# A change to a kernel

A Trainium2 kernel in raw Bass. Each change is traced through the code before it is run; then its result is given, and at the end why.

## The inputs

The reference program's inputs, by name, type and shape:

~~~text
x: float32 [100000, 128]
src: int32 [25000]
dst: int32 [25000]
L0_gnn_W1: float32 [256, 128]
L0_gnn_b1: float32 [128]
L0_gnn_W2: float32 [128, 128]
L0_gnn_b2: float32 [128]
L1_gnn_W1: float32 [128, 128]
L1_gnn_b1: float32 [128]
L1_gnn_W2: float32 [128, 128]
L1_gnn_b2: float32 [128]
L1_gnn_Wres: float32 [128, 128]
L1_gnn_bres: float32 [128]
~~~

## The kernel

This version passes the check below. Parts that the changes do not touch are left out, as marked.

~~~python
from contextlib import ExitStack
import concourse.bass as bass
from concourse import mybir
FP32 = mybir.dt.float32
BF16 = mybir.dt.bfloat16
FP16 = mybir.dt.float16
I32 = mybir.dt.int32
ALU = mybir.AluOpType
ACT = mybir.ActivationFunctionType
AX = mybir.AxisListType
P = 128
EPS = 1e-5
TILES = 4
ROWS = TILES * P
SLOTS = 4
BIG = 1 << 21
LOWEST = -3.0e38
PART = 512
def gnn_program(nc, x, src, dst, e_w1, e_b1, e_w2, e_b2, w1, b1, w2, b2, wres, bres, out):
    N, D = x.shape
    E = src.shape[0]
    UNITS = -(-N // ROWS)
    BODIES = UNITS // SLOTS
    assert UNITS == BODIES * SLOTS and N % 32 == 0 and (UNITS * ROWS - N) % TILES == 0
    GROUPS = -(-E // ROWS)
    OF_PARITY = [len(range(q, GROUPS, 2)) for q in range(2)]
    ETILES = GROUPS * TILES
    FULL = E // P
    REST = E - FULL * P
    STEPS = GROUPS + 3
    HEAD = 8
    FIRST_A = HEAD + STEPS
    A_STEPS = 4
    A_UNITS = GROUPS // A_STEPS
    A_LAST = FIRST_A + A_UNITS
    BORDER = A_LAST + STEPS - GROUPS
    FIRST_B = BORDER + SLOTS
    FIRST_C = FIRST_B + STEPS
    SRC_FIRST = GROUPS
    LAST = BODIES - 1
    XD_SLOTS = 2 * SLOTS
    FLIGHT = 16
    EVEN = 16
    PART_ROWS = (FULL - P) // EVEN * EVEN
    EARLY = GROUPS // 2 + 1
    assert FIRST_C + SLOTS < UNITS and D == P and N <= PART * PART
    ctx = ExitStack()
    with ctx:
        def sb(name, shape, dt=FP32):
            return ctx.enter_context(nc.sbuf_tensor(name, shape, dt))
        def ps(name):
            return ctx.enter_context(nc.psum_tensor(name, [P, ROWS], FP32))
        def sem(name):
            return ctx.enter_context(nc.semaphore(name))
        def sems(name, n):
            return [sem(f"{name}{i}") for i in range(n)]
        x1e_table = nc.dram_tensor("x1e_table", [2 * GROUPS * ROWS, D], FP32, kind="Internal").ap()
        x1eT_spill = nc.dram_tensor("x1eT_spill", [P, GROUPS * ROWS], FP32, kind="Internal").ap()
        src_dram = nc.dram_tensor("src_dram", [ETILES, P], FP32, kind="Internal").ap()
        mask_dram = nc.dram_tensor("mask_dram", [2, ETILES, P], BF16, kind="Internal").ap()
        ident = sb("ident", [P, P])
        center = sb("center", [P, P])
        raw = sb("raw", [P, 6, P])
        W1A, W1B, EW2, W1R, W2R, RES = range(6)
        wd = sb("wd", [P, P])
        wc1 = sb("wc1", [P, P])
        wc2 = sb("wc2", [P, P])
        wcr = sb("wcr", [P, P])
        wtmp = sb("wtmp", [P, 3, P])
        bias_cols = sb("bias_cols", [P, 3])
        brow = sb("brow", [P, 3, P])
# ... lines 72 to 81 left out
        WHOLE = E // ROWS
        assert WHOLE % SLOTS == 0
        WHOLE_TILES = FULL - WHOLE * TILES
        LATE = WHOLE - SLOTS
# ... lines 86 to 109 left out
        zsT_sum = scanT
        sumT = xsT
        eh2T = ehT
        src_bc = sb("src_bc", [P, SLOTS, ROWS])
        steps = shared[:, 2:6, :].bitcast(FP16).rearrange("p n (h d) -> p n h d", h=2)
        match = sb("match", [P, 2, ROWS], FP16)
        deltas = sb("deltas", [P, 2, 2, P], FP16)
        first = sb("first", [P, 2])
        place_w = sb("place_w", [P, 4], FP16)
        row_number = sb("row_number", [P, 1], I32)
        src_value, valid = ehT[:, 0, 0:2 * P], ehT[:, 0, 2 * P:4 * P]
        int_parts = ehT[:, 1, :].bitcast(I32).rearrange("p (a n) -> p a n", a=2)
        parts = x1eT[:, 0, :].rearrange("p (a n) -> p a n", a=2)
        parts_above = x1eT[:, 1, :].rearrange("p (a n) -> p a n", a=2)
        places = shared[:, 0, 0:2 * ETILES].rearrange("p (n c) -> p n c", c=2)
        own_row, to_match = shared[:, 1, 0:ETILES], shared[:, 1, ETILES:2 * ETILES]
        psT = ps("psT")
        psH = ps("psH")
        psY = [ps("psY0"), ps("psY1")]
        psE = [ps(f"psE{i}") for i in range(4)]
        s_w = sem("weights_loaded")
        s_i = sem("indices_loaded")
        s_is = sem("src_indices_loaded")
        s_iz = sem("index_pads_written")
        s_last = sem("last_dst_loaded")
        s_c = sem("constants_built")
        s_turn = sem("scatter_turn")
        s_c2 = sem("center_built")
        s_dv = sem("setup_vector_steps")
        s_pe = sem("setup_tensor_steps")
        s_mst = sem("masks_stored")
        s_srcst = sem("src_values_stored")
        s_above = sem("parts_above_loaded")
        s_deltas = sem("deltas_built")
        s_place = sem("places_ready")
        s_rown = sem("row_numbers_written")
        s_own = sem("own_rows_written")
        src_loaded = sems("src_loaded", SLOTS)
        steps_done = sem("steps_done")
        cand_done = sem("cand_done")
        match_done = sem("match_done")
        pos_done = sem("pos_done")
        places_done = sem("places_done")
        x_loaded = sems("x_loaded", SLOTS)
        stored = sems("stored", SLOTS)
        bn1_done = sem("bn1_done")
        var1_done = sem("var1_done")
        x1_done = sem("x1_done")
        t_done = sem("t_done")
        xT_done = sem("xT_done")
        w1_done = sem("w1_done")
        hT_done = sem("hT_done")
        y_done = sem("y_done")
        var2_done = sem("var2_done")
        std_done = sem("std_done")
        rstd_done = sem("rstd_done")
        o_done = sem("o_done")
        landed = sems("indirect_landed", FLIGHT)
        mask_loaded = sems("mask_loaded", 2)
# ... lines 169 to 172 left out
        ehT_done = sem("ehT_done")
        m_done = sem("m_done")
        max_done = sem("max_done")
        zT_done = sem("zT_done")
        bt_done = sem("bt_done")
        ts_done = sem("ts_done")
        varz_done = sem("varz_done")
        bnx_done = sem("bnx_done")
        varx_done = sem("varx_done")
        stde_done = sem("stde_done")
        rstde_done = sem("rstde_done")
        x1e_done = sem("x1e_done")
        scaled_done = sem("scaled_done")
        xt_done = sem("xt_done")
        x1eT_done = sem("x1eT_done")
        spilled = sems("spilled", 2)
        tabled = sems("tabled", 2)
        own_tabled = sems("own_tabled", 2)
        maskb_loaded = sems("maskb_loaded", 2)
        x1eT_loaded = sems("x1eT_loaded", 2)
        zt_done = sem("zt_done")
        sum_done = sem("sum_done")
        hsum_done = sem("hsum_done")
        we_done = sem("we_done")
        eh2_done = sem("eh2_done")
        ye_done = sem("ye_done")
        vary_done = sem("vary_done")
        res_done = sem("res_done")
        SRC_IDX_STEP = 2
        WEIGHT_STEPS = SRC_IDX_STEP + 7
        SRC_STEP = WEIGHT_STEPS + 2
        SCAT_STEP = WEIGHT_STEPS + 4
        MASK_STEP = WEIGHT_STEPS + 6
        IDX_STEP = WEIGHT_STEPS + 7
        PARTS_STEP = IDX_STEP + 4
        SETUP_STEPS = PARTS_STEP + 1
        BODY_SHIFT = (SLOTS * ROWS).bit_length() - 1
        assert SLOTS * ROWS == 1 << BODY_SHIFT
        HALF = P * P
        A_ROWS, B_ROWS, Y_ROWS = slice(0, TILES), slice(TILES, 2 * TILES), slice(2 * TILES, 3 * TILES)
        def is_unit(n):
            return 0 <= n < UNITS
        def is_group(g):
            return 0 <= g < GROUPS
        def src_number(g):
            return TILES * (g + (SLOTS if g >= EARLY else 0))
        def dst_number(g):
            return TILES * (g + (EARLY if g < SLOTS else GROUPS))
        def z_number(g):
            return TILES * (2 * GROUPS + g)
        def scatter_number(g):
            return TILES * (3 * GROUPS + g)
        def await_landing(eng, n):
            eng.wait_ge(landed[n % FLIGHT], 16 * (n // FLIGHT + 1))
        def wait(eng, s, n):
            if n > 0:
                eng.wait_ge(s, n)
        def tiles(ap):
            return ap.rearrange("p (t d) -> p t d", t=TILES)
        def cut(t):
            return slice(t * P, (t + 1) * P)
        def xd_rows(g):
            return (src_bc if g // SLOTS % 2 else xd_early)[:, g % SLOTS, :]
        def group_rows(g):
            return edge_rows[:, g * ROWS:(g + 1) * ROWS]
        def joint(s):
            return slice(0 if s >= 2 else TILES, 2 * TILES if s <= GROUPS else TILES)
        def is_joint(s):
            return 1 <= s <= GROUPS + 1
        def roots_of(n, y=False):
            first = 0 if is_unit(n + 2) else TILES
            last = 3 * TILES if y else 2 * TILES if is_unit(n - 3) else TILES
            return slice(first, last)
        def walk(head, dense, lead_s, step_s, lead_a, step_a, lead_b, step_b, lead_b_early=False):
            for n in range(HEAD):
                head(n)
            lead_s()
            for s in range(STEPS):
                step_s(s, HEAD + s)
            lead_a()
            for s in range(GROUPS):
                step_a(s, FIRST_A + s // A_STEPS if s // A_STEPS < A_UNITS else None, s % A_STEPS)
            for s in range(GROUPS, STEPS):
                step_a(s, None, 0)
                dense(A_LAST + s - GROUPS)
            if lead_b_early:
                lead_b()
            for n in range(BORDER, FIRST_B):
                dense(n)
            if not lead_b_early:
                lead_b()
            for s in range(STEPS):
                step_b(s, FIRST_B + s)
            for n in range(FIRST_C, UNITS + 3):
                dense(n)
        block = ctx.enter_context(nc.Block(no_gpsimd_drain=True))
        @block.sync
        def _(sp):
            def rows_of(a, n):
                base = min(n * ROWS, N - ROWS)
                return a[base:base + ROWS, :].rearrange("(p r) d -> p (r d)", p=P)
            def load(n):
                if is_unit(n):
                    wait(sp, x1_done, n - SLOTS + 1)
                    sp.dma_start(x_in[:, n % SLOTS, :], rows_of(x, n)).then_inc(x_loaded[n % SLOTS], 16)
            def store(n):
                if is_unit(n):
                    wait(sp, o_done, n + 1)
                    own = slice((UNITS * ROWS - N) // TILES if n == UNITS - 1 else 0, P)
                    sp.dma_start(rows_of(out, n)[own, :], o_rows[own, n % SLOTS, :]).then_inc(stored[n % SLOTS], 16)
            def dense(n):
                load(n + SLOTS)
                store(n - 4)
                if n == UNITS + 2:
                    store(n - 3)
            def store_sources():
                sp.wait_ge(s_dv, SRC_STEP)
                for h in range(2):
                    rows = P if h == 0 else ETILES - P
                    sp.dma_start(src_dram[h * P:h * P + rows, :], src_value[0:rows, cut(h)]).then_inc(s_srcst, 16)
            def store_masks():
                sp.wait_ge(s_dv, MASK_STEP)
                for m in range(2):
                    for h in range(2):
                        rows = P if h == 0 else ETILES - P
                        sp.dma_start(mask_dram[m, h * P:h * P + rows, :], mask_rows[0:rows, m, h, :]).then_inc(s_mst, 16)
            def load_parts_above():
                sp.wait_ge(s_dv, PARTS_STEP)
                sp.dma_start(parts_above[EVEN:P, :, :], parts[EVEN - 1:P - 1, :, :]).then_inc(s_above, 16)
                sp.dma_start(parts_above[1:EVEN, :, :], parts[0:EVEN - 1, :, :]).then_inc(s_above, 16)
                sp.dma_start(parts_above[0:1, :, P:2 * P], parts[P - 1:P, :, 0:P]).then_inc(s_above, 16)
            def head(n):
                dense(n)
                if n == 2:
                    store_sources()
                if n == 4:
                    store_masks()
                if n == 5:
                    load_parts_above()
            def feed_s(g):
                if is_group(g):
                    wait(sp, match_done, g - 3)
                    sp.dma_start(src_bc[:, g % SLOTS, :], src_dram.rearrange("t e -> (t e)")[g * ROWS:(g + 1) * ROWS]
                                 .unsqueeze(0).broadcast_to([P, ROWS])).then_inc(src_loaded[g % SLOTS], 16)
            def lead_s():
                sp.wait_ge(s_srcst, 32)
                feed_s(0)
                feed_s(1)
            def step_s(s, n):
                dense(n)
                feed_s(s + 2)
            def load_mask(g):
                if is_group(g):
                    wait(sp, max_done, g - 1)
                    sp.dma_start(mask[:, g % 2, :], mask_dram[0].rearrange("t e -> (t e)")[g * ROWS:(g + 1) * ROWS]
                                 .unsqueeze(0).broadcast_to([P, ROWS])).then_inc(mask_loaded[g % 2], 16)
            def store_x1e(g):
                if is_group(g):
                    wait(sp, x1e_done, g + 1)
                    sp.dma_start(x1e_table[g * ROWS:(g + 1) * ROWS, :].rearrange("(t p) d -> p t d", p=P),
                                 tiles(x1e_rows[:, g % 2, :])).then_inc(tabled[g % 2], 16)
            def store_own(g):
                if is_group(g):
                    at = (GROUPS + g) * ROWS
                    wait(sp, scaled_done, g + 1)
                    sp.dma_start(x1e_table[at:at + ROWS, :].rearrange("(t p) d -> p t d", p=P),
                                 tiles(group_rows(g))).then_inc(own_tabled[g % 2], 16)
            def spill(g):
                if is_group(g):
                    wait(sp, x1eT_done, g + 1)
                    sp.dma_start(x1eT_spill[:, g * ROWS:(g + 1) * ROWS], x1eT[:, g % 2, :]).then_inc(spilled[g % 2], 16)
            def lead_a():
                sp.wait_ge(match_done, GROUPS)
                sp.wait_ge(s_mst, 64)
                load_mask(0)
            def step_a(s, n, h):
                if n is not None and h == 0:
                    dense(n)
                spill(s - 2)
                store_own(s - 2)
                store_x1e(s - 2)
                load_mask(s + 1)
            def feed_b(g):
                if is_group(g):
                    wait(sp, sum_done, g - 1)
                    sp.dma_start(mask[:, g % 2, :], mask_dram[1].rearrange("t e -> (t e)")[g * ROWS:(g + 1) * ROWS]
                                 .unsqueeze(0).broadcast_to([P, ROWS])).then_inc(maskb_loaded[g % 2], 16)
                    wait(sp, ye_done, g - 1)
                    sp.dma_start(x1eT[:, g % 2, :], x1eT_spill[:, g * ROWS:(g + 1) * ROWS]).then_inc(x1eT_loaded[g % 2], 16)
            def lead_b():
                for q in range(2):
                    sp.wait_ge(spilled[q], 16 * OF_PARITY[q])
                sp.wait_ge(max_done, GROUPS)
                feed_b(0)
            def step_b(s, n):
                dense(n)
                feed_b(s + 1)
            def load_second(to, a, done):
                rows = a.rearrange("(j p) -> j p", p=P)
                sp.dma_start(to[0:PART_ROWS, :], rows[0:PART_ROWS, :]).then_inc(done, 16)
                sp.dma_start(to[PART_ROWS:FULL - P, :], rows[PART_ROWS:FULL - P, :]).then_inc(done, 16)
            def load_indices(n, a, done):
                sp.dma_start(idx_in[:, n, 0, :], a[0:HALF].rearrange("(j p) -> j p", p=P)).then_inc(done, 16)
                load_second(idx_in[:, n, 1, :], a[HALF:FULL * P], done)
                sp.dma_start(idx_in[FULL - P:FULL - P + 1, n, 1, 0:REST],
                             a[FULL * P:E].rearrange("(j p) -> j p", j=1)).then_inc(done, 16)
# ... lines 379 to 398 left out
            sp.dma_start(last_dst[0:1, WHOLE:WHOLE + WHOLE_TILES],
                         dst[WHOLE * ROWS:FULL * P].rearrange("(o g e) -> o g e", o=1, e=P)[:, :, P - 1],
                         allow_slow_non_contiguous=True).then_inc(s_last, 16)
            sp.dma_start(last_dst[0:1, 0:WHOLE], dst[0:WHOLE * ROWS].rearrange("(o g e) -> o g e", o=1, e=ROWS)[:, :, ROWS - 1],
                         allow_slow_non_contiguous=True).then_inc(s_last, 16)
            walk(head, dense, lead_s, step_s, lead_a, step_a, lead_b, step_b, lead_b_early=True)
            for k in range(SLOTS):
                sp.wait_ge(stored[k], 16 * BODIES)
        @block.gpsimd
        def _(pool):
            nc.gpsimd.memset(idx_in[:, 0, :, :], 0).then_inc(s_iz, 1)
            nc.gpsimd.memset(ident[:, :], 0.0)
            nc.gpsimd.memset(center[:, :], -1.0 / P).then_inc(s_c2, 1)
            nc.gpsimd.memset(idx_in[:, 1, :, :], 0)
            nc.gpsimd.memset(idx_in[:, 2, :, :], BIG)
            nc.gpsimd.memset(idx_in[:, 3:5, :, :], -1).then_inc(s_iz, 1)
            pool.wait_ge(s_c2, 1)
            nc.gpsimd.affine_select(out=ident[:, :], in_=ident[:, :], compare_op=ALU.not_equal, fill=1.0,
                                    base=0, pattern=[[-1, P]], channel_multiplier=1)
            nc.gpsimd.affine_select(out=center[:, :], in_=center[:, :], compare_op=ALU.not_equal, fill=1.0 - 1.0 / P,
                                    base=0, pattern=[[-1, P]], channel_multiplier=1).then_inc(s_c, 1)
            nc.gpsimd.iota(row_number[:, :], pattern=[[0, 1]], base=0, channel_multiplier=1).then_inc(s_rown, 1)
            nc.gpsimd.iota(idx[:, 3, 0:ETILES], pattern=[[P, ETILES]], base=GROUPS * ROWS,
                           channel_multiplier=1).then_inc(s_own, 1)
            pool.wait_ge(s_dv, SRC_IDX_STEP)
            SRC, DST, SCAT, PLACE = range(4)
            limit = pool.alloc_register("last_row")
            pool.reg_mov(limit, N - 1)
            def gather(to, table, what, t, n):
                if n >= FLIGHT:
                    await_landing(pool, n - FLIGHT)
                nc.gpsimd.indirect_dma_start(to, None, table, bass.IndirectOffsetOnAxis(idx[:, what, t:t + 1], 0)).then_inc(landed[n % FLIGHT], 16)
            def scatter(table, frm, t, n):
                await_landing(pool, n - FLIGHT)
                nc.gpsimd.indirect_dma_start(table, bass.IndirectOffsetOnAxis(idx[:, SCAT, t:t + 1], 0), frm, None,
                                             bounds_check=limit, oob_is_err=False).then_inc(landed[n % FLIGHT], 16)
            def gather_src(g):
                for t in range(TILES):
                    gather(edge_rows[:, cut(g * TILES + t)], x, SRC, g * TILES + t, src_number(g) + t)
            def gather_dst(g):
                wait(pool, tx_done, g - XD_SLOTS + 1)
                for t in range(TILES):
                    gather(xd_rows(g)[:, cut(t)], x, DST, g * TILES + t, dst_number(g) + t)
            for g in range(SRC_FIRST):
                gather_src(g)
                if g == EARLY - 1:
                    pool.wait_ge(s_dv, IDX_STEP)
                    for d in range(SLOTS):
                        gather_dst(d)
# ... lines 448 to 457 left out
            def stores_needed(at):
                earlier = pool.value_load(stores_16[0:1, at:at + 1], min_val=0, max_val=16 * LAST)
                return pool.snap(earlier + 16)
            def await_stores(count):
                for k in range(SLOTS):
                    pool.wait_ge(stored[k], count)
                pool.nop().then_inc(s_turn, 1)
            def last_group_of(g):
                return g + SLOTS - 1 if g < LATE else g
            pool.wait_ge(s_dv, SETUP_STEPS)
            count = stores_needed(last_group_of(0))
            for g in range(WHOLE):
# ... lines 470 to 472 left out
                for t in range(TILES):
                    if t == TILES - 1 and (g % SLOTS == SLOTS - 1 or g >= LATE):
                        count = stores_needed(last_group_of(g + 1) if g + 1 < WHOLE else WHOLE)
                    scatter(out, edge_rows[:, cut(g * TILES + t)], g * TILES + t, scatter_number(g) + t)
            for g in range(WHOLE, GROUPS):
                pool.wait_ge(res_done, g + 1)
                for t in range(TILES):
                    await_stores(count if t < WHOLE_TILES else 16 * BODIES)
                    if t + 1 < WHOLE_TILES:
                        count = stores_needed(WHOLE + t + 1)
# ... lines 483 to 486 left out
        def _(dve):
            v = nc.vector
            step = [0]
            def link(ins):
                step[0] += 1
                ins.then_inc(s_dv, 1)
                dve.wait_ge(s_dv, step[0])
            def stats(bn, rows, done):
                for t in range(TILES):
                    last = v.bn_stats(bn[:, t, :], rows[:, cut(t)])
                last.then_inc(done, 1)
            def center_scale(to, rows, mv, rs, done):
                for t in range(TILES):
                    last = v.tensor_scalar(to[:, cut(t)], rows[:, cut(t)], mv[:, t, 0:1], rs[:, t:t + 1],
                                           ALU.subtract, ALU.mult)
                last.then_inc(done, 1)
            def norm1_stats(n):
                if is_unit(n):
                    dve.wait_ge(x_loaded[n % SLOTS], 16 * (n // SLOTS + 1))
                    stats(bn_a[:, n % 2, :, :], x_in[:, n % SLOTS, :], bn1_done)
            def norm1_var(n):
                if is_unit(n):
                    dve.wait_ge(bn1_done, n + 1)
                    for t in range(TILES):
                        last = v.bn_aggr(mv[:, (n - 2) % SLOTS, t, :], bn_a[:, n % 2, t, :])
                    last.then_inc(var1_done, 1)
            def recip(n, y=False):
                part = roots_of(n, y)
                dve.wait_ge(std_done, n + 3)
                v.reciprocal(rs[:, n % SLOTS, part], sd[:, n % SLOTS, part]).then_inc(rstd_done, 1)
            def norm1_scale(n):
                if is_unit(n):
                    slot = (n - 2) % SLOTS
                    dve.wait_ge(rstd_done, n + 1)
                    wait(dve, t_done, n - 1)
                    center_scale(x1[:, n % 2, :], x_in[:, n % SLOTS, :], mv[:, slot, A_ROWS, :], rs[:, slot, A_ROWS],
                                 x1_done)
            def finish(n):
                if is_unit(n):
                    slot = (n + 3) % SLOTS
                    dve.wait_ge(rstd_done, n + 6)
                    if n == FIRST_B - 3:
                        dve.wait_ge(o_done, n)
                    wait(dve, stored[n % SLOTS], 16 * (n // SLOTS))
                    v.tensor_tensor(tiles(o_rows[:, n % SLOTS, :]), tiles(psY[n % 2][:, :]),
                                    rs[:, slot, B_ROWS].unsqueeze(2).broadcast_to([P, TILES, P]),
                                    ALU.mult).then_inc(o_done, 1)
            def dense(n):
                if n > 0:
                    norm1_scale(n + 1)
                norm1_var(n + 2)
                norm1_stats(n + 3)
                recip(n)
                if n >= FIRST_B:
                    finish(n - 3)
            def compare(g):
                if is_group(g):
                    r = g % SLOTS
                    dve.wait_ge(src_loaded[r], 16 * (g // SLOTS + 1))
                    wait(dve, pos_done, g - SLOTS + 1)
                    v.tensor_scalar(steps[:, r, 0, :], src_bc[:, r, :], first[:, 0:1], None, ALU.is_ge)
                    v.tensor_scalar(steps[:, r, 1, :], src_bc[:, r, :], first[:, 1:2], None,
                                    ALU.is_ge).then_inc(steps_done, 1)
            def find(g):
                if is_group(g):
                    q = g % 2
                    dve.wait_ge(cand_done, g + 1)
                    wait(dve, pos_done, g - 1)
                    v.tensor_tensor(match[:, q, :], psE[q][:, :], src_bc[:, g % SLOTS, :],
                                    ALU.is_equal).then_inc(match_done, 1)
            def keep_places(g):
                if is_group(g):
                    dve.wait_ge(pos_done, g + 1)
                    v.tensor_copy(places[:, g * TILES:(g + 1) * TILES, :],
                                  psE[2 + g % 2][:, 0:2 * TILES]
                                  .rearrange("p (n c) -> p n c", c=2)).then_inc(places_done, 1)
            def lead_s():
                dve.wait_ge(s_above, 48)
                v.tensor_tensor(deltas[:, :, :, :].rearrange("p a h j -> p a (h j)"), parts, parts_above,
                                ALU.subtract).then_inc(s_deltas, 1)
            def step_s(s, n):
                compare(s)
                norm1_scale(n + 1)
                find(s - 2)
                norm1_var(n + 2)
                norm1_stats(n + 3)
                recip(n)
                keep_places(s - 3)
# ... lines 575 to 586 left out
            def copy_xs(g):
                if is_group(g):
                    dve.wait_ge(ts_done, g + 1)
                    wait(dve, eh_done, g - 1)
                    v.tensor_copy(xsT[:, g % 2, :], psE[0][:, :]).then_inc(xsT_done, 1)
            def xs_stats(g):
                if is_group(g):
                    for t in range(TILES):
                        await_landing(dve, src_number(g) + t)
                    stats(bn_x, group_rows(g), bnx_done)
            def xs_var(g):
                if is_group(g):
                    dve.wait_ge(bnx_done, g + 1)
                    for t in range(TILES):
                        last = v.bn_aggr(mv_e[:, (g + 1) % 2, TILES + t, :], bn_x[:, t, :])
                    last.then_inc(varx_done, 1)
            def both_recip(s):
                if is_joint(s):
                    part = joint(s)
                    dve.wait_ge(stde_done, s)
                    v.reciprocal(rs_e[:, s % 2, part], sd_e[:, s % 2, part]).then_inc(rstde_done, 1)
# ... lines 608 to 617 left out
            def segment_max(g):
                if is_group(g):
# ... lines 620 to 623 left out
                    v.tensor_tensor_scan(scanT[:, q, :], mask[:, q, :], psE[2][:, :],
                                         0.0 if g == 0 else scanT[:, 1 - q, ROWS - 1:ROWS],
                                         ALU.add, ALU.max).then_inc(max_done, 1)
            def residual0(g):
                if is_group(g):
                    q = g % 2
                    dve.wait_ge(max_done, g + 1)
                    dve.wait_ge(xdT_done, g + 1)
                    wait(dve, bt_done, g - 1)
                    v.scalar_tensor_tensor(out=zT[:, q, :], in0=scanT[:, q, :], scalar=bias_cols[:, 1:2],
                                           in1=xdT[:, q, :], op0=ALU.add, op1=ALU.add).then_inc(zT_done, 1)
            def step_a(s, n, h):
# ... lines 636 to 642 left out
                if n is not None:
                    if h == 0:
                        norm1_scale(n + 1)
                    if h == 1:
                        norm1_var(n + 2)
                    if h == 2:
                        norm1_stats(n + 3)
                    if h == A_STEPS - 1:
                        recip(n)
            def segment_sum(g):
                if is_group(g):
# ... lines 654 to 657 left out
                    v.tensor_tensor_scan(zsT_sum[:, q, :], mask[:, q, :], psE[0][:, :],
                                         0.0 if g == 0 else zsT_sum[:, 1 - q, ROWS - 1:ROWS],
                                         ALU.mult, ALU.add).then_inc(sum_done, 1)
            def add_dst(g):
                if is_group(g):
                    q = g % 2
                    dve.wait_ge(x1eT_loaded[q], 16 * (g // 2 + 1))
                    dve.wait_ge(sum_done, g + 1)
                    wait(dve, we_done, g - 1)
                    v.tensor_tensor(sumT[:, q, :], zsT_sum[:, q, :], x1eT[:, q, :], ALU.add).then_inc(hsum_done, 1)
            def lead_b():
                dve.wait_ge(eh_done, GROUPS)
            def step_b(s, n):
                norm1_scale(n + 1)
                norm1_var(n + 2)
                norm1_stats(n + 3)
                segment_sum(s)
                add_dst(s)
                recip(n, is_group(s - 2))
                finish(n - 3)
            v.memset(eps_col[:, :], EPS)
            v.memset(place_w[:, 1:2], 1.0)
            v.memset(place_w[:, 2:3], float(P))
            v.memset(place_w[:, 3:4], 0.0)
            v.memset(parts_above[0:1, :, 0:P], 0.0)
            dve.wait_ge(s_rown, 1)
            v.tensor_copy(place_w[:, 0:1], row_number[:, :])
            dve.wait_ge(s_is, 16 * 4)
            link(v.tensor_copy(idx_f[:, 0, :, :], idx_in[:, 0, :, :]))
            norm1_stats(0)
            norm1_var(0)
            dve.wait_ge(s_pe, 1)
            link(v.tensor_copy(idx[:, 0, :], psE[0][:, 0:2 * P]))
            assert step[0] == SRC_IDX_STEP
            norm1_stats(1)
            recip(-2)
            norm1_var(1)
            norm1_scale(0)
            recip(-1)
            dve.wait_ge(s_w, 16 * 11)
            dve.wait_ge(s_c, 1)
            v.tensor_tensor(wd[:, :], raw[:, W1A, :], raw[:, W1B, :], ALU.subtract)
            link(v.tensor_tensor(wtmp[:, 0, :], raw[:, RES, :], ident[:, :], ALU.add))
            norm1_scale(1)
            dve.wait_ge(s_pe, 2)
            v.tensor_copy(wc1[:, :], psE[2][:, 0:P])
            link(v.tensor_copy(wtmp[:, 1:3, :], psE[2][:, P:3 * P].rearrange("p (a b) -> p a b", a=2)))
            link(v.tensor_tensor(brow[:, 2, :], brow[:, 0, :], brow[:, 1, :], ALU.add))
            link(v.reduce_sum(bsum[:, 0:1], brow[:, 2, :], axis=AX.X))
            link(v.tensor_scalar(bsum[:, 1:2], bsum[:, 0:1], 1.0 / P, None, ALU.mult))
            link(v.tensor_scalar(brow[:, 2, :], brow[:, 2, :], bsum[:, 1:2], None, ALU.subtract))
            dve.wait_ge(s_pe, 3)
            v.tensor_copy(wc2[:, :], psE[3][:, P:2 * P])
            link(v.scalar_tensor_tensor(out=wcr[:, :], in0=brow[:, 2, :], scalar=1.0 / P, in1=psE[3][:, 0:P],
                                        op0=ALU.mult, op1=ALU.add))
            assert step[0] == WEIGHT_STEPS
            norm1_stats(2)
            def set_sources():
                dve.wait_ge(s_i, 16 * 18)
                link(v.tensor_copy(idx_f[:, 1:5, :, :], idx_in[:, 1:5, :, :]))
                v.tensor_scalar(first[:, :], idx_f[:, 2, :, 0], 1.0 / PART, 1.0, ALU.mult, ALU.add)
                link(v.tensor_scalar(src_value, idx_f[:, 0, :, :].rearrange("p h e -> p (h e)"), 1.0 / PART, 1.0,
                                     ALU.mult, ALU.add))
                assert step[0] == SRC_STEP
            def set_scatters():
                link(v.tensor_tensor(same[:, :, :], idx_f[:, 1, :, :], idx_f[:, 3, :, :], ALU.is_equal))
                link(v.scalar_tensor_tensor(out=idx_f[:, 2, :, :], in0=same[:, :, :], scalar=float(BIG),
                                            in1=idx_f[:, 2, :, :], op0=ALU.mult, op1=ALU.add))
                assert step[0] == SCAT_STEP
            def set_masks():
                link(v.tensor_tensor(same[:, :, :], idx_f[:, 1, :, :], idx_f[:, 4, :, :], ALU.is_equal))
                v.tensor_scalar(mask_rows[:, 0, :, :], same[:, :, :], 1.0, -LOWEST, ALU.subtract, ALU.mult)
                link(v.tensor_copy(mask_rows[:, 1, :, :], same[:, :, :]))
                assert step[0] == MASK_STEP
            def set_indices():
                dve.wait_ge(s_pe, 4)
                v.tensor_copy(idx[:, 1, :], psE[1][:, 0:2 * P])
                link(v.tensor_copy(idx[:, 2, :], psE[1][:, 2 * P:4 * P]))
                assert step[0] == IDX_STEP
            def set_parts():
                dst_in = idx_in[:, 2, :, :].rearrange("p h e -> p (h e)")
                v.tensor_scalar(int_parts[:, 0, :], dst_in, PART.bit_length() - 1, None, ALU.arith_shift_right)
                link(v.tensor_scalar(int_parts[:, 1, :], dst_in, PART - 1, None, ALU.bitwise_and))
                link(v.tensor_copy(parts, int_parts))
                link(v.tensor_scalar(valid, idx_f[:, 2, :, :].rearrange("p h e -> p (h e)"), float(BIG), None, ALU.is_lt))
                v.scalar_tensor_tensor(out=parts[:, 0, :], in0=parts[:, 0, :], scalar=1.0, in1=valid,
                                       op0=ALU.add, op1=ALU.mult)
                link(v.scalar_tensor_tensor(out=parts[:, 1, :], in0=parts[:, 1, :], scalar=1.0 / PART, in1=valid,
                                            op0=ALU.mult, op1=ALU.mult))
                assert step[0] == PARTS_STEP
            def set_stores():
                dve.wait_ge(s_last, 32)
                link(v.tensor_scalar(stores_16[:, :], last_dst[:, :], BODY_SHIFT, 4, ALU.arith_shift_right,
                                     ALU.logical_shift_left))
                assert step[0] == SETUP_STEPS
            def head(n):
                dense(n)
                if n == 1:
                    set_sources()
                    set_scatters()
                if n == 2:
                    set_masks()
                if n == 3:
                    set_indices()
                    set_parts()
                if n == 4:
                    set_stores()
            walk(head, dense, lead_s, step_s, lead_a, step_a, lead_b, step_b)
        @block.scalar
        def _(act):
# ... lines 768 to 772 left out
            for n, r in enumerate((b2, bres)):
                act.dma_start(brow[:, n, :], r.unsqueeze(0).broadcast_to([P, P])).then_inc(s_w, 16)
            def relu(n):
                if is_unit(n):
                    act.wait_ge(w1_done, n + 1)
                    wait(act, y_done, n - 1)
                    a.activation(hT[:, n % 2, :], psH[:, :], ACT.Relu, bias=bias_cols[:, 2:3]).then_inc(hT_done, 1)
            def copy_xT(n):
                if is_unit(n):
                    act.wait_ge(t_done, n + 1)
                    wait(act, y_done, n - 3)
                    a.activation(xT[:, n % SLOTS, :], psT[:, :], ACT.Copy, bias=1.0).then_inc(xT_done, 1)
            def squares(unused, rows, var, done):
                for t in range(TILES):
                    last = a.activation(unused[:, cut(t)], rows[:, cut(t)], ACT.Square, scale=P ** -0.5,
                                        accum_out=var[:, t, 1:2])
                last.then_inc(done, 1)
            def norm2_var(n):
                if is_unit(n):
                    act.wait_ge(y_done, n + 1)
                    squares(junk[:, 0, :], psY[n % 2], mv[:, (n + 3) % SLOTS, B_ROWS, :], var2_done)
            def root(n, y=False):
                part = roots_of(n, y)
                if is_unit(n + 2):
                    act.wait_ge(var1_done, n + 3)
                if is_unit(n - 3):
                    act.wait_ge(var2_done, n - 2)
                a.activation(sd[:, n % SLOTS, part], mv[:, n % SLOTS, part, 1], ACT.Sqrt,
                             bias=eps_col[:, 0:1]).then_inc(std_done, 1)
            def finish(n):
                if is_unit(n):
                    slot = (n + 3) % SLOTS
                    act.wait_ge(rstd_done, n + 6)
                    wait(act, stored[n % SLOTS], 16 * (n // SLOTS))
                    for t in range(TILES):
                        last = a.activation(o_rows[:, n % SLOTS, cut(t)], psY[n % 2][:, cut(t)], ACT.Copy,
                                            scale=rs[:, slot, TILES + t:TILES + t + 1])
                    last.then_inc(o_done, 1)
            def dense(n):
                norm2_var(n - 3)
                relu(n - 1)
                root(n)
                copy_xT(n)
                if n < FIRST_B:
                    finish(n - 3)
            def head(n):
                if n == 0:
                    copy_xT(0)
                    root(0)
                else:
                    dense(n)
            def nothing():
                pass
            def step_s(s, n):
                dense(n)
            def copy_xd(g):
                if is_group(g):
                    act.wait_ge(tx_done, g + 1)
                    wait(act, eh_done, g - 1)
                    wait(act, zT_done, g - 1)
                    a.copy(xdT[:, g % 2, :], psE[1][:, :]).then_inc(xdT_done, 1)
            def z_var(g):
                if is_group(g):
                    act.wait_ge(bt_done, g + 1)
                    squares(junk[:, 1, :], psE[3], mv_e[:, g % 2, 0:TILES, :], varz_done)
            def relu0(g):
                if is_group(g):
                    act.wait_ge(eh_done, g + 1)
                    wait(act, m_done, g - 1)
                    a.activation(ehT[:, g % 2, :], psE[0][:, :], ACT.Relu, bias=bias_cols[:, 0:1]).then_inc(ehT_done, 1)
            def both_roots(s):
                if is_joint(s):
                    part = joint(s)
                    if part.start == 0:
                        act.wait_ge(varz_done, s - 1)
                    if part.stop > TILES:
                        act.wait_ge(varx_done, s)
                    a.activation(sd_e[:, s % 2, part], mv_e[:, s % 2, part, 1], ACT.Sqrt,
                                 bias=eps_col[:, 0:1]).then_inc(stde_done, 1)
            def scale_xs(s):
# ... lines 853 to 861 left out
            def copy_x1eT(g):
                if is_group(g):
                    q = g % 2
                    act.wait_ge(xt_done, g + 1)
                    wait(act, spilled[q], 16 * (g // 2))
                    a.activation(x1eT[:, q, :], psE[1][:, :], ACT.Copy, bias=1.0).then_inc(x1eT_done, 1)
            def lead_a():
                copy_xd(0)
            def step_a(s, n, h):
# ... lines 871 to 876 left out
                if n is not None:
                    if h == 0:
                        relu(n - 1)
                    if h == 1:
                        copy_xT(n)
                    if h == 2:
                        norm2_var(n - 3)
                        root(n)
                    if h == A_STEPS - 1:
                        finish(n - 3)
            def relu1(g):
                if is_group(g):
                    act.wait_ge(we_done, g + 1)
                    wait(act, ye_done, g - 1)
                    a.activation(eh2T[:, g % 2, :], psE[1][:, :], ACT.Relu, bias=bias_cols[:, 2:3]).then_inc(eh2_done, 1)
            def y_var(g, n):
                if is_group(g):
                    act.wait_ge(ye_done, g + 1)
                    squares(junk[:, 1, :], psE[2 + g % 2], mv[:, n % SLOTS, Y_ROWS, :], vary_done)
            def y_ready(g):
                if is_group(g):
                    act.wait_ge(vary_done, g + 1)
            def finish1(g, n):
                if is_group(g):
                    act.wait_ge(rstd_done, n + 3)
                    for t in range(TILES):
                        at = 2 * TILES + t
                        last = a.activation(edge_rows[:, cut(g * TILES + t)], psE[2 + g % 2][:, cut(t)],
                                            ACT.Copy, scale=rs[:, n % SLOTS, at:at + 1])
                    last.then_inc(res_done, 1)
            def step_b(s, n):
                finish1(s - 3, n - 1)
                norm2_var(n - 3)
                relu(n - 1)
                relu1(s - 1)
                y_var(s - 2, n)
                copy_xT(n)
                y_ready(s - 2)
                root(n, is_group(s - 2))
            root(-2)
            root(-1)
            act.wait_ge(s_w, 16 * 11)
            walk(head, dense, nothing, step_s, lead_a, step_a, nothing, step_b)
        @block.tensor
        def _(pe):
            t_ = nc.tensor
            def transpose4(to, rows, done=None, number=None):
                for t in range(TILES):
                    if number is not None:
                        await_landing(pe, number + t)
                    last = t_.transpose(to[:, cut(t)], rows[:, cut(t)], ident[:, :])
                if done is not None:
                    last.then_inc(done, 1)
            def product_rows(to, h, xt, done):
                for t in range(TILES):
                    t_.matmul(to[:, cut(t)], h[:, cut(t)], wc2[:, :], start=t == 0, stop=False, skip_group_check=True)
                    last = t_.matmul(to[:, cut(t)], xt[:, cut(t)], wcr[:, :], start=False, stop=t == TILES - 1,
                                     skip_group_check=True)
                last.then_inc(done, 1)
            def first_product(n):
                if is_unit(n):
                    pe.wait_ge(xT_done, n + 1)
                    wait(pe, hT_done, n)
                    t_.matmul(psH[:, :], wc1[:, :], xT[:, n % SLOTS, :], start=True, stop=True).then_inc(w1_done, 1)
            def transposed(n):
                if is_unit(n):
                    pe.wait_ge(x1_done, n + 1)
                    wait(pe, xT_done, n)
                    transpose4(psT, x1[:, n % 2, :], t_done)
            def second_product(n):
                if is_unit(n):
                    pe.wait_ge(hT_done, n + 1)
                    wait(pe, o_done, n - 1)
                    product_rows(psY[n % 2], hT[:, n % 2, :], xT[:, n % SLOTS, :], y_done)
            def first_half(n):
                first_product(n - 1)
                transposed(n)
            def dense(n):
                first_half(n)
                second_product(n - 2)
            def transpose_indices():
                pe.wait_ge(s_dv, SCAT_STEP)
                for n in range(2):
                    for h in range(2):
                        last = t_.transpose(psE[1][:, cut(2 * n + h)], idx_f[:, 1 + n, h, :], ident[:, :])
                last.then_inc(s_pe, 1)
            def head(n):
                if n > 0:
                    first_half(n)
                if n == 2:
                    pe.wait_ge(s_dv, WEIGHT_STEPS)
                second_product(n - 2)
                if n == 2:
                    transpose_indices()
            def lead_s():
                pe.wait_ge(s_dv, IDX_STEP)
                pe.wait_ge(s_deltas, 1)
            def candidates(g):
                if is_group(g):
                    q = g % 2
                    pe.wait_ge(steps_done, g + 1)
                    wait(pe, match_done, g - 1)
                    for a in range(2):
                        for h in range(2):
                            last = t_.matmul(psE[q][:, :], deltas[:, a, h, :], steps[:, g % SLOTS, h, :],
                                             start=a + h == 0, stop=a + h == 2)
                    last.then_inc(cand_done, 1)
            def place(g):
                if is_group(g):
                    q, r = g % 2, g % SLOTS
                    pe.wait_ge(match_done, g + 1)
                    wait(pe, places_done, g - 1)
                    for t in range(TILES):
                        to = psE[2 + q][:, 2 * t:2 * t + 2]
                        t_.matmul(to, match[:, q, cut(t)], place_w[:, 0:2], start=True, stop=False,
                                  skip_group_check=True)
                        t_.matmul(to, steps[:, r, 0, cut(t)], place_w[:, 2:4], start=False, stop=False,
                                  skip_group_check=True)
                        last = t_.matmul(to, steps[:, r, 1, cut(t)], place_w[:, 2:4], start=False, stop=True,
                                         skip_group_check=True)
                    last.then_inc(pos_done, 1)
            def step_s(s, n):
                candidates(s - 1)
                first_half(n)
                second_product(n - 2)
                place(s - 2)
            def transpose_in(g):
                if is_group(g):
                    wait(pe, ehT_done, g)
                    transpose4(psE[0], group_rows(g), ts_done, src_number(g))
                    wait(pe, xdT_done, g)
                    wait(pe, x1eT_done, g - 2)
                    transpose4(psE[1], xd_rows(g), tx_done, dst_number(g))
            def lead_a():
                pe.wait_ge(match_done, GROUPS)
                pe.wait_ge(places_done, GROUPS)
                transpose_in(0)
            def edge_product1(g):
                if is_group(g):
                    q = g % 2
                    pe.wait_ge(xsT_done, g + 1)
                    pe.wait_ge(xdT_done, g + 1)
                    t_.matmul(psE[0][:, :], wd[:, :], xdT[:, q, :], start=True, stop=False)
                    t_.matmul(psE[0][:, :], raw[:, W1B, :], xsT[:, q, :], start=False, stop=True).then_inc(eh_done, 1)
            def edge_product2(g):
                if is_group(g):
                    pe.wait_ge(ehT_done, g + 1)
                    wait(pe, max_done, g)
                    t_.matmul(psE[2][:, :], raw[:, EW2, :], ehT[:, g % 2, :], start=True, stop=True).then_inc(m_done, 1)
            def center_z(g):
                if is_group(g):
                    q = g % 2
                    pe.wait_ge(zT_done, g + 1)
                    wait(pe, x1e_done, g)
                    for t in range(TILES):
                        last = t_.matmul(psE[3][:, cut(t)], zT[:, q, cut(t)], center[:, :], start=t == 0,
                                         stop=t == TILES - 1, skip_group_check=True)
                    last.then_inc(bt_done, 1)
            def transpose_x1e(g):
                if is_group(g):
                    pe.wait_ge(x1e_done, g + 1)
                    pe.wait_ge(xdT_done, min(g + 3, GROUPS))
                    wait(pe, x1eT_done, g)
                    transpose4(psE[1], x1e_rows[:, g % 2, :], xt_done)
# ... lines 1041 to 1053 left out
            def transpose_src(g):
                if is_group(g):
                    wait(pe, sum_done, g)
                    transpose4(psE[0], group_rows(g), zt_done, z_number(g))
            def edge_product3(g):
                if is_group(g):
                    q = g % 2
                    pe.wait_ge(hsum_done, g + 1)
                    wait(pe, eh2_done, g)
                    t_.matmul(psE[1][:, :], wc1[:, :], sumT[:, q, :], start=True, stop=True).then_inc(we_done, 1)
            def edge_product4(g):
                if is_group(g):
                    q = g % 2
                    pe.wait_ge(eh2_done, g + 1)
                    wait(pe, res_done, g - 1)
                    product_rows(psE[2 + q], eh2T[:, q, :], x1eT[:, q, :], ye_done)
            def lead_b():
                pe.wait_ge(x1eT_done, GROUPS)
                pe.wait_ge(max_done, GROUPS)
            def step_b(s, n):
                first_half(n)
                edge_product3(s - 1)
                transpose_src(s)
                second_product(n - 2)
                edge_product4(s - 1)
            pe.wait_ge(s_c, 1)
            pe.wait_ge(s_dv, 1)
            for h in range(2):
                last = t_.transpose(psE[0][:, cut(h)], idx_f[:, 0, h, :], ident[:, :])
            last.then_inc(s_pe, 1)
            transposed(0)
            pe.wait_ge(s_w, 16 * 11)
            pe.wait_ge(s_dv, SRC_IDX_STEP + 1)
            t_.matmul(psE[2][:, 0:P], center[:, :], raw[:, W1R, :], start=True, stop=True)
            t_.matmul(psE[2][:, P:2 * P], wtmp[:, 0, :], center[:, :], start=True, stop=True)
            t_.transpose(psE[2][:, 2 * P:3 * P], raw[:, W2R, :], ident[:, :]).then_inc(s_pe, 1)
            pe.wait_ge(s_dv, SRC_IDX_STEP + 2)
            t_.matmul(psE[3][:, 0:P], wtmp[:, 1, :], center[:, :], start=True, stop=True)
            t_.matmul(psE[3][:, P:2 * P], wtmp[:, 2, :], center[:, :], start=True, stop=True).then_inc(s_pe, 1)
            walk(head, dense, lead_s, step_s, lead_a, step_a, lead_b, step_b)
_INS = ["x", "src", "dst", "L0_gnn_W1", "L0_gnn_b1", "L0_gnn_W2", "L0_gnn_b2", "L1_gnn_W1", "L1_gnn_b1",
        "L1_gnn_W2", "L1_gnn_b2", "L1_gnn_Wres", "L1_gnn_bres"]
def kernel(**inputs):
    import numpy as np
    import concourse.bacc as bacc
    from concourse.bass_utils import run_bass_kernel_spmd
    nc = bacc.Bacc("TRN2", target_bir_lowering=False, num_devices=1)
    arrays, args = {}, []
    for name in _INS:
        a = np.ascontiguousarray(inputs[name])
        arrays[f"in_{name}"] = a
        args.append(nc.dram_tensor(f"in_{name}", a.shape, mybir.dt.from_np(a.dtype), kind="ExternalInput").ap())
    shape = inputs["x"].shape
    args.append(nc.dram_tensor("out_0", shape, FP32, kind="ExternalOutput").ap())
    gnn_program(nc, *args)
    r = run_bass_kernel_spmd(nc, [arrays], core_ids=[0])
    return r.results[0]["out_0"]
~~~

## The check

Each version is built for the chip and then run in the instruction-level simulator with its race detector on. The run must end, and the outputs must be finite and agree with the reference within bounds. A version can fail by a data race, a semaphore race, a deadlock, NaN or inf, wrong values, a read of memory that it has not written, or a refusal by the build. The simulator fills memory that was never written with NaN and refuses most reads of bytes that still belong to an earlier tile.

## Change 1, to the kernel above

~~~diff
--- before.py
+++ after.py
@@ -136,6 +136,7 @@
         s_turn = sem("scatter_turn")
         s_c2 = sem("center_built")
         s_dv = sem("setup_vector_steps")
+        s_copied = sem("weights_copied")
         s_pe = sem("setup_tensor_steps")
         s_mst = sem("masks_stored")
         s_srcst = sem("src_values_stored")
@@ -199,7 +200,7 @@
         vary_done = sem("vary_done")
         res_done = sem("res_done")
         SRC_IDX_STEP = 2
-        WEIGHT_STEPS = SRC_IDX_STEP + 7
+        WEIGHT_STEPS = SRC_IDX_STEP + 6
         SRC_STEP = WEIGHT_STEPS + 2
         SCAT_STEP = WEIGHT_STEPS + 4
         MASK_STEP = WEIGHT_STEPS + 6
@@ -534,7 +535,7 @@
             def dense(n):
                 if n > 0:
                     norm1_scale(n + 1)
-                norm1_var(n + 2)
+                    norm1_var(n + 2)
                 norm1_stats(n + 3)
                 recip(n)
                 if n >= FIRST_B:
@@ -699,19 +700,16 @@
             v.tensor_tensor(wd[:, :], raw[:, W1A, :], raw[:, W1B, :], ALU.subtract)
             link(v.tensor_tensor(wtmp[:, 0, :], raw[:, RES, :], ident[:, :], ALU.add))
             norm1_scale(1)
-            dve.wait_ge(s_pe, 2)
-            v.tensor_copy(wc1[:, :], psE[2][:, 0:P])
-            link(v.tensor_copy(wtmp[:, 1:3, :], psE[2][:, P:3 * P].rearrange("p (a b) -> p a b", a=2)))
             link(v.tensor_tensor(brow[:, 2, :], brow[:, 0, :], brow[:, 1, :], ALU.add))
             link(v.reduce_sum(bsum[:, 0:1], brow[:, 2, :], axis=AX.X))
             link(v.tensor_scalar(bsum[:, 1:2], bsum[:, 0:1], 1.0 / P, None, ALU.mult))
             link(v.tensor_scalar(brow[:, 2, :], brow[:, 2, :], bsum[:, 1:2], None, ALU.subtract))
+            norm1_stats(2)
+            norm1_var(2)
             dve.wait_ge(s_pe, 3)
-            v.tensor_copy(wc2[:, :], psE[3][:, P:2 * P])
             link(v.scalar_tensor_tensor(out=wcr[:, :], in0=brow[:, 2, :], scalar=1.0 / P, in1=psE[3][:, 0:P],
                                         op0=ALU.mult, op1=ALU.add))
             assert step[0] == WEIGHT_STEPS
-            norm1_stats(2)
             def set_sources():
                 dve.wait_ge(s_i, 16 * 18)
                 link(v.tensor_copy(idx_f[:, 1:5, :, :], idx_in[:, 1:5, :, :]))
@@ -815,12 +813,20 @@
                 copy_xT(n)
                 if n < FIRST_B:
                     finish(n - 3)
+            def keep_weights():
+                act.wait_ge(s_pe, 2)
+                a.copy(wc1[:, :], psE[2][:, 0:P])
+                a.copy(wtmp[:, 1:3, :], psE[2][:, P:3 * P].rearrange("p (a b) -> p a b", a=2)).then_inc(s_copied, 1)
+                act.wait_ge(s_pe, 3)
+                a.copy(wc2[:, :], psE[3][:, P:2 * P]).then_inc(s_copied, 1)
             def head(n):
+                norm2_var(n - 3)
+                relu(n - 1)
+                copy_xT(n)
                 if n == 0:
-                    copy_xT(0)
-                    root(0)
-                else:
-                    dense(n)
+                    keep_weights()
+                root(n)
+                finish(n - 3)
             def nothing():
                 pass
             def step_s(s, n):
@@ -965,6 +971,7 @@
                     first_half(n)
                 if n == 2:
                     pe.wait_ge(s_dv, WEIGHT_STEPS)
+                    pe.wait_ge(s_copied, 2)
                 second_product(n - 2)
                 if n == 2:
                     transpose_indices()
@@ -1087,7 +1094,7 @@
             t_.matmul(psE[2][:, 0:P], center[:, :], raw[:, W1R, :], start=True, stop=True)
             t_.matmul(psE[2][:, P:2 * P], wtmp[:, 0, :], center[:, :], start=True, stop=True)
             t_.transpose(psE[2][:, 2 * P:3 * P], raw[:, W2R, :], ident[:, :]).then_inc(s_pe, 1)
-            pe.wait_ge(s_dv, SRC_IDX_STEP + 2)
+            pe.wait_ge(s_copied, 1)
             t_.matmul(psE[3][:, 0:P], wtmp[:, 1, :], center[:, :], start=True, stop=True)
             t_.matmul(psE[3][:, P:2 * P], wtmp[:, 2, :], center[:, :], start=True, stop=True).then_inc(s_pe, 1)
             walk(head, dense, lead_s, step_s, lead_a, step_a, lead_b, step_b)
~~~

### Trace

**1. The hunks.**
- New semaphore `s_copied`.
- `WEIGHT_STEPS` goes from 9 to 8, so every later `s_dv` constant drops by one.
- Vector `dense(0)` no longer runs `norm1_var(2)`.
- Vector setup loses `dve.wait_ge(s_pe, 2)`, the copies into `wc1`, `wtmp[:, 1:3, :]` (one link) and `wc2`. `norm1_stats(2)` and `norm1_var(2)` now precede `dve.wait_ge(s_pe, 3)`.
- Scalar gains `keep_weights`, three copies out of `psE[2]` and `psE[3]`, and `head` is rewritten.
- Tensor `head(2)` also waits `s_copied >= 2`.
- The `psE[3]` matmuls wait `s_copied >= 1` instead of `s_dv >= 4`.

**2. The `s_dv` count.** The links are now: `idx_f` copy 1, `idx[:, 0, :]` copy 2, `wtmp[:, 0, :]` 3, four bias links 4 to 7, `wcr` 8. `SRC_IDX_STEP + 6` is 8, so the assert holds. The later constants are relative: `SRC_STEP` 10, `SCAT_STEP` 12, `MASK_STEP` 14, `IDX_STEP` 15, matching two, two, two and one links. `pe.wait_ge(s_dv, SRC_IDX_STEP + 1)` is 3 and still names the `wtmp[:, 0, :]` write.

**3. The moved statistics.** Setup issues `norm1_stats` for 0, 1, 2 and `norm1_var` for 0, 1, 2. `dense(0)` then issues `norm1_stats(3)` and `recip(0)`, and `dense(1)` issues `norm1_var(3)`. So `bn1_done` and `var1_done` count in the old sequence. `norm1_var(2)` waits `bn1_done >= 3`, raised by the instruction group just before it.

Does `norm1_var(2)` overwrite `mv[:, 0, ...]` too early? Slot (2 − 2) % 4 = 0 has no earlier reader: `root(-2)` and `root(-1)` read slots 2 and 3. `root(0)` reads slot 0 behind `act.wait_ge(var1_done, n + 3)`, which is 3.

`norm1_stats(2)` overwrites `bn_a[:, 0]`, read by `norm1_var(0)`. `recip(-2)` waited `std_done >= 1`, which followed `var1_done >= 1`, so that read had completed. `norm1_stats(3)` overwrites `bn_a[:, 1]`, and `recip(-1)` likewise covers `var1_done >= 2`.

**4. Is there a cycle in the setup?**
- Tensor: `transposed(0)` needs `x1_done >= 1`, from `norm1_scale(0)`, which precedes every weight step. It raises `t_done` to 1.
- Tensor: after `s_dv >= 3` the `psE[2]` group takes `s_pe` to 2.
- Scalar: `head(0)` skips `norm2_var(-3)` and `relu(-1)`, runs `copy_xT(0)` on `t_done >= 1`, waits `s_pe >= 2`, and raises `s_copied` to 1.
- Tensor: the `psE[3]` matmuls take `s_pe` to 3.
- Scalar: the `wc2` copy takes `s_copied` to 2, then `root(0)` needs `var1_done >= 3`, raised before `dve.wait_ge(s_pe, 3)`.
- Vector: `wcr` gives `s_dv` 8, and `recip(0)` waits `std_done >= 3`, which `root(0)` supplies.

Every wait has a producer that is not behind it. `s_copied` has one incrementing engine and two in-order increments, so waits 1 and 2 are unambiguous.

**5. The new Scalar order.** `copy_xT(n)` now precedes `root(n)`. `copy_xT(n)` needs `t_done >= n + 1`, hence `x1_done >= n + 1` from `norm1_scale(n)`, which waits `rstd_done >= n + 1`. That is `recip(n - 2)`, fed by `root(n - 2)`, already issued.
- n = 1: `relu(0)` waits `w1_done >= 1` from `first_product(0)`, then `copy_xT(1)` waits `transposed(1)`.
- n = 4: `wait(act, y_done, 1)` is met by `second_product(0)` in Tensor `head(2)`.
- n = 7: `y_done >= 4` comes from Tensor `head(5)`, which needs `o_done >= 2` from Scalar `head(4)`.

`finish(n - 3)` was already unconditional here, since n < 8 < `FIRST_B`. No cycle forms.

**6. `psE[2]` and its readers.** The writes end in the transpose that carries `.then_inc(s_pe, 1)`, and `act.wait_ge(s_pe, 2)` covers them. Vector no longer touches `psE[2]` in setup, so Scalar reads that bank alone. The next write is `place(0)`, long after Tensor passed `s_copied >= 2`. The operands are fp32 PSUM in and fp32 SBUF out on Scalar; `copy_xd` uses the same instruction, and the 3-D view stays within each partition's 2 KiB row.

`wc1` is first read by `first_product(0)`. Its copy carries no increment, but it precedes the `wtmp` copy on the Scalar queue, which the Trainium skill, PSUM — Partial Sum Buffer, calls strict FIFO. Tensor waits `s_copied >= 1` before entering `walk`. `wtmp[:, 1:3, :]` is covered directly by that wait, and `wc2` by `pe.wait_ge(s_copied, 2)` ahead of `second_product(0)`. `wcr` keeps `pe.wait_ge(s_dv, WEIGHT_STEPS)`.

**7. `psE[3]` now has two readers.** `ps` allocates `[P, ROWS]` fp32, which is 512 × 4 = 2048 bytes per partition, one bank. After the change:
- Scalar: `act.wait_ge(s_pe, 3)`, then `a.copy(wc2[:, :], psE[3][:, P:2 * P])`, bytes 512 to 1023, partitions 0 to 127.
- Vector: `dve.wait_ge(s_pe, 3)`, then `scalar_tensor_tensor(out=wcr[:, :], ..., in1=psE[3][:, 0:P], ...)`, bytes 0 to 511, partitions 0 to 127.

Previously both reads sat on the Vector queue. Does anything order the two now?

From Scalar to Vector: Vector never waits on `s_copied`. Its last wait on a Scalar semaphore is `std_done >= 2` in `recip(-1)`, raised by `root(-1)`, which precedes `keep_weights`. Indirectly, `s_pe >= 3` implies `s_copied >= 1`, which covers the `psE[2]` copies and not the `wc2` copy.

From Vector to Scalar: `keep_weights` waits only on `s_pe`. `s_pe` 3 derives from `s_dv >= 3`, five links before `wcr`. The wait `var1_done >= 3` comes after the copy, and it is raised before the `wcr` instruction in any case.

Both reads are therefore released by the same increment of `s_pe`, with no edge between them. The Trainium skill, PSUM — Partial Sum Buffer, states that two different engines on one bank and quadrant at once collide. This includes a ScalarE read against a VectorE read and disjoint columns, and colliding readers get wrong data. All four quadrants are shared here, so this is an unordered PSUM bank conflict.

**8. The removed waits.** `dve.wait_ge(s_pe, 2)` guarded only the `psE[2]` reads; the bias links need `s_w`, which is still waited at 16 × 11. Later Tensor writes of `psE[3]` (`place(1)`) follow both `s_dv >= 8` and `s_copied >= 2`. The bodies left out (`lead_a`, `step_a` and the others) are not judged.

**9. Weighing.** The link count holds, every setup and head wait can be met, and each moved weight has a writer ordered before its first reader. One fault remains: the Scalar copy of `wc2` and the Vector computation of `wcr` read the single bank `psE[3]` with nothing between them, on every schedule, during setup. The bytes are disjoint and both accesses are reads, so a detector working by address alone would let it through and the values would be right. One working by bank should report it before any dense unit completes. The forecast is a PSUM bank conflict.

Verdict before the run: it fails with a data race (chance of passing: 22 in 100).

### Result

The version failed with a data race.

~~~text
PsumBankConflict: PSUM bank conflict (core 0): Activation READ(psE3) and the earlier DVE READ(psE3) both use PSUM bank 7, partitions 0-31, and nothing orders them: the earlier instruction is DVE instruction #49 and engine Activation is only synchronized with DVE instructions through #32.
Prior Instruction I-4783 : DVE TensorScalarPtr wait:S[setup_tensor_steps]>=3 out=[dt.float32@wcr_set:[[128, 128], [1, 128]]] in=[dt.float32@brow_set+256:[[384, 128], [1, 128]], 0.0078125, dt.float32@psE3_set:[[512, 128], [1, 128]]] op0=AluOpType.mult reverse0=False op1=AluOpType.add reverse1=False apply_transpose=False is_tensor_scalar_addr=False is_scalar_tensor_tensor=True is_tensor_tensor_scan=False negate_second_output=False  update:S[setup_vector_steps]++1
Current Instruction I-10993 : ACT TensorCopy wait:S[setup_tensor_steps]>=3 out=[dt.float32@wc2_set:[[128, 128], [1, 128]]] in=[dt.float32@psE3_set+128:[[512, 128], [1, 128]]]  update:S[weights_copied]++1
~~~

## Trying a fix

Step 7 found it: DVE #49 is the `wcr` instruction reading `psE[3][:, 0:P]`, the Activation TensorCopy is the `wc2` copy, and both wait only `setup_tensor_steps` >= 3 on bank 7. Vector must wait for the second `s_copied` increment, which that copy already raises.

~~~diff
--- before.py
+++ after.py
@@ -708,4 +708,5 @@
             norm1_var(2)
             dve.wait_ge(s_pe, 3)
+            dve.wait_ge(s_copied, 2)
             link(v.scalar_tensor_tensor(out=wcr[:, :], in0=brow[:, 2, :], scalar=1.0 / P, in1=psE[3][:, 0:P],
                                         op0=ALU.mult, op1=ALU.add))
~~~

`s_copied` 2 follows the completed `wc2` read, so the `wcr` read of bank 7 comes after it. No cycle arises: `keep_weights` needs only `t_done` 1, `s_pe` 3 and, through Tensor, `s_dv` 3, all raised earlier. The `s_dv` counts stay and `s_copied` ends at 2. The remaining risk is a second fault behind the first, in the rewritten Scalar `head` or the moved statistics; their waits recount cleanly. Chance of passing: 90 in 100.

The patched version passed the check.

The run confirms that the added wait orders the two reads of `psE[3]`; the patched version was not run on a chip. The patch cures the fault and gives up only the overlap of those two reads. "Vector must wait" is too strong: Scalar could instead wait for `s_dv >= WEIGHT_STEPS` before its `wc2` copy, since `wcr` needs no later `s_copied` increment than the first. No other printed place needs mending.

## Why change 1 failed

The rule comes from the Trainium skill, PSUM — Partial Sum Buffer: two engines on one bank and quadrant at once collide, read against read and disjoint columns included. In the passing kernel both reads stood on the Vector queue, so one engine alone read the bank during setup. A chip would be harmed whenever the two reads overlap in time: the same page reports a collision error and wrong data for colliding readers (not run).

The trace in hindsight. The forecast was right. Step 7 decided it, and it holds. The doubt in step 9, whether the detector works by address or by bank, is settled: the message reports a bank conflict for reads of disjoint columns. Step 6 ordered `wc1` by the Scalar queue's strict FIFO together with Tensor's wait for `s_copied >= 1`; the patched version keeps those lines unchanged, which settles the checker's view and nothing about the chip. Step 8 declined to judge the left-out bodies, and the verdict did not rest on them. The trace named no second fault, and the patched version showed none.

To carry over. When a PSUM access moves to another engine, list every remaining access, read or write, to that 2 KiB bank in the same 32-partition quadrants, not only to those columns. If two engines' accesses there have nothing that orders them, as when one semaphore count releases both, they need a wait between them, or different banks or quadrants, or, for two reads, one engine for both.
